# A change to a kernel

A Trainium2 kernel in raw Bass. Each change is traced through the code before it is run; then its result is given, and at the end why.

## The inputs

From the reference program:

~~~python
kernel_name = 'mk_conv_attn_hybrid_d4_conv_nchw128_r4_ca248a'
~~~

The reference program's inputs, by name, type and shape:

~~~text
x: float32 [16, 32, 16, 16]
L0_conv_A: float32 [16, 16]
L0_conv_Bm: float32 [16, 64]
L0_conv_Cm: float32 [64, 16]
L0_conv_D: float32 [64]
L0_conv_W_in: float32 [64, 32]
L0_conv_b_in: float32 [64]
L0_conv_W_out: float32 [32, 64]
L0_conv_b_out: float32 [32]
L0_conv_gamma: float32 [32]
L0_conv_beta: float32 [32]
L1_conv_w1: float32 [16, 32]
L1_conv_b1: float32 [16]
L1_conv_a1: float32 []
L1_conv_w2: float32 [16, 32]
L1_conv_b2: float32 [16]
L1_conv_a2: float32 []
L1_conv_wa: float32 [32, 32]
L1_conv_ba: float32 [32]
L1_conv_aa: float32 []
L2_attn_wq: float32 [32, 32]
L2_attn_wk: float32 [32, 32]
L2_attn_wv: float32 [32, 32]
L2_attn_wo: float32 [32, 32]
L2_attn_lora_A_q: float32 [8, 32]
L2_attn_lora_B_q: float32 [32, 8]
L2_attn_lora_A_k: float32 [8, 32]
L2_attn_lora_B_k: float32 [32, 8]
L2_attn_lora_A_v: float32 [8, 32]
L2_attn_lora_B_v: float32 [32, 8]
L2_ffn_W: float32 [32, 32]
L2_ffn_V: float32 [32, 32]
L2_ffn_gamma: float32 [32]
L2_ffn_beta: float32 [32]
L3_attn_fwd_in_proj: float32 [32, 164]
L3_attn_fwd_conv_w: float32 [96, 4]
L3_attn_fwd_conv_b: float32 [96]
L3_attn_fwd_A_log: float32 [4]
L3_attn_fwd_dt_bias: float32 [4]
L3_attn_fwd_D: float32 [4]
L3_attn_fwd_norm_w: float32 [64]
L3_attn_fwd_out_proj: float32 [64, 32]
L3_attn_bwd_in_proj: float32 [32, 164]
L3_attn_bwd_conv_w: float32 [96, 4]
L3_attn_bwd_conv_b: float32 [96]
L3_attn_bwd_A_log: float32 [4]
L3_attn_bwd_dt_bias: float32 [4]
L3_attn_bwd_D: float32 [4]
L3_attn_bwd_norm_w: float32 [64]
L3_attn_bwd_out_proj: float32 [64, 32]
L3_ffn_ffn_w1: float32 [33, 19, 32, 128]
L3_ffn_ffn_b1: float32 [33, 19, 128]
L3_ffn_ffn_w2: float32 [33, 19, 128, 32]
L3_ffn_ffn_b2: float32 [33, 19, 32]
L3_ffn_wq: float32 [33, 19, 32, 32]
L3_ffn_wk: float32 [33, 19, 32, 32]
L3_ffn_wv: float32 [33, 19, 32, 32]
L3_ffn_wo: float32 [33, 19, 32, 32]
L3_ffn_attn_mask: bool [33, 19]
L3_ffn_ffn_mask: bool [33, 19]
~~~

## The kernel

This version passes the check below. Parts that the changes do not touch are left out, as marked.

~~~python
from contextlib import ExitStack
import numpy as np
import concourse.bass as bass
from concourse import mybir
ALU = mybir.AluOpType
ACT = mybir.ActivationFunctionType
F32 = mybir.dt.float32
BF16 = mybir.dt.bfloat16
U32 = mybir.dt.uint32
I32 = mybir.dt.int32
AX = mybir.AxisListType.X
P = 128
B, C, T = 16, 32, 256
G = P // C
J = B // G
N = J * T
HALF = N // 2
TT = T // P
HEADS = 4
HD = C // HEADS
E2 = 2 * C
NS = 16
PH = E2 // HEADS
K = 4
NB, NOPS, HID = 33, 19, 128
STEPS = 6
assert STEPS * STEPS >= NB
EPS = 1e-5
MASKED = -1e30
ROWS = 2 * G * HEADS
WEIGHTS = [
    ("ident", P), ("avg_c", P), ("avg_by_group", G), ("block", P), ("eps", 1), ("one", 1),
    ("L0_W_in", P), ("L0_BmT", P), ("L0_AT", P), ("L0_Cm", P), ("L0_W_outT", P),
    ("L0_D", 1), ("L0_b_in", 1), ("L0_W_inT", E2), ("L0_beta", 1), ("L0_gamma", 1), ("L0_b_out", 1),
    ("ones_row", HALF),
    ("L1_w1T", P), ("L1_w2T", P), ("L1_waT", P),
    ("L1_b1", 1), ("L1_b2", 1), ("L1_ba", 1), ("L1_a1", 1), ("L1_a2", 1), ("L1_aa", 1),
    ("neg_ident", P), ("ones32", C), ("group_mask", G),
    ("L2_wqT", P), ("L2_wkT", P), ("L2_wvT", P),
    ("L2_A_q", P), ("L2_A_k", P), ("L2_A_v", P), ("L2_B_qT", P), ("L2_B_kT", P), ("L2_B_vT", P),
    ("cos", T), ("sin", T), ("head_mask", G * HEADS), ("L2_wo_by_head", C),
# ... lines 42 to 48 left out
COL = {}
NW = 0
for _n, _w in WEIGHTS:
    COL[_n] = (NW, _w)
    NW += _w
CONSTS = [("identb", P), ("zeros", P), ("mask_above", P), ("mask_below", P), ("zeros2", P)]
CCOL = {}
NC = 0
# ... lines 57 to 59 left out
def hybrid_block(nc, x, weights, consts, w1, b1, w2, b2, wq, wk, wv, wo, attn_mask, ffn_mask, out, upto=99, dump=None):
    with ExitStack() as ctx:
        def sb(name, shape, dt=F32):
            return ctx.enter_context(nc.sbuf_tensor(name, shape, dt))
        class Signals(dict):
            def __missing__(self, what):
                self[what] = ctx.enter_context(nc.semaphore("s_" + what.replace(" ", "_")))
                return self[what]
        s = Signals()
        class Chain:
            def __init__(self, eng, sem):
                self.eng, self.sem, self.n = eng, sem, 0
            def __call__(self, ins):
                self.n += 1
                ins.then_inc(self.sem, 1)
                self.eng.wait_ge(self.sem, self.n)
        ps = ctx.enter_context(nc.psum_tensor("ps", [P, 8, HALF], F32))
        wsb = sb("wsb", [P, NW])
        csb = sb("csb", [P, NC], BF16)
        def W(name, rows=P):
            at, w = COL[name]
            return wsb[0:rows, at:at + w]
        def CB(name, rows=P):
            at, w = CCOL[name]
            return csb[0:rows, at:at + w]
        def CB_pair(first, second):
            assert CCOL[first][0] + CCOL[first][1] == CCOL[second][0]
            return csb[:, CCOL[first][0]:CCOL[second][0] + CCOL[second][1]]
        def banks(a, b):
            return ps[:, a:b, :].rearrange("p a b -> p (a b)")
        X = sb("X", [P, N])
# ... lines 91 to 93 left out
        xn = sb("xn", [P, N])
        u_w = sb("u_w", [P, P])
        g1 = sb("g1", [P, P])
        g2 = sb("g2", [P, P])
        d_wout = sb("d_wout", [E2, P])
        z_b = sb("z_b", [E2, 1])
        u_brow = sb("u_brow", [1, P])
        o_b = sb("o_b", [P, 1])
        st = sb("st", [P, J, T + 1])
        bn6 = sb("bn6", [P, J, 6])
        mv = sb("mv", [P, J, 2])
        rstd = sb("rstd", [P, J])
        prob = sb("prob", [P, 2, 3 * HALF])
        prob6 = prob[:].rearrange("p a (b c) -> p (a b) c", c=HALF)
        oat = sb("oat", [P, N])
        lora = sb("lora", [P, 3, P])
        den = sb("den", [P, N])
        vt = sb("vt", [P, J * TT, P])
        arena = sb("arena", [P, 29696])
        class Arena:
            def __init__(self):
                self.at = 0
            def __call__(self, *dims):
                n = int(np.prod(dims))
                v = arena[:, self.at:self.at + n]
                self.at += n
                assert self.at <= 29696
                names = " ".join("abcd"[:len(dims)])
                if len(dims) == 1:
                    return v
                return v.rearrange(f"p ({names}) -> p {names}", **dict(zip("abcd", dims)))
        at = Arena()
        pr = at(3, N)
# ... lines 127 to 130 left out
        at = Arena()
# ... lines 132 to 139 left out
        fst = sb("fst", [P, 8])
        at = Arena()
# ... lines 142 to 165 left out
        Xj = X[:].rearrange("p (j t) -> p j t", j=J)
        def halves(t):
            return [t[:, h * HALF:(h + 1) * HALF] for h in range(2)]
        def norm_tensor(pe, n):
            for h in range(2):
                pe.wait_ge(s["X ready"], n + 1)
                nc.tensor.matmul(ps[:, h, :], W("avg_c"), halves(X)[h], start=True, stop=True).then_inc(s["mean"], 1)
            for h in range(2):
                pe.wait_ge(s["squares"], 2 * n + h + 1)
                for jt in range(h * 4, h * 4 + 4):
                    mm = nc.tensor.matmul(ps[:, h, jt * G:(jt + 1) * G], sq[:, jt * P:(jt + 1) * P], W("avg_by_group"),
                                          start=True, stop=True)
                mm.then_inc(s["variance"], 1)
            for h in range(2):
                pe.wait_ge(s["1/sigma"], 2 * n + h + 1)
                for jt in range(h * 4, h * 4 + 4):
                    mm = nc.tensor.matmul(ps[:, 2 + h, (jt % 4) * P:(jt % 4 + 1) * P],
                                          sq[:, jt * P:(jt + 1) * P], W("ident"),
                                          start=True, stop=True)
                mm.then_inc(s["1/sigma rows"], 1)
        def norm_vector(dve, n):
            for h in range(2):
                dve.wait_ge(s["mean"], 2 * n + h + 1)
                nc.vector.tensor_tensor(halves(xc)[h], halves(X)[h], ps[:, h, :], ALU.subtract).then_inc(s["centred"], 1)
            for h in range(2):
                dve.wait_ge(s["sigma"], 2 * n + h + 1)
                cols = sigma[:, h * 4 * G:(h + 1) * 4 * G]
                nc.vector.reciprocal(cols, cols).then_inc(s["1/sigma by token"], 1)
                dve.wait_ge(s["1/sigma by token"], 2 * n + h + 1)
                nc.vector.tensor_copy(halves(sq)[h].rearrange("p (a c) -> p a c", c=C),
                                      cols.unsqueeze(2).to_broadcast([P, 4 * G, C])).then_inc(s["1/sigma"], 1)
            for h in range(2):
                dve.wait_ge(s["1/sigma rows"], 2 * n + h + 1)
                nc.vector.tensor_tensor(halves(xn)[h], halves(xc)[h], ps[:, 2 + h, :], ALU.mult).then_inc(s["normalised"], 1)
        def norm_scalar(act, n):
            act.preload_act_table(ACT.Sqrt)
            for h in range(2):
                act.wait_ge(s["centred"], 2 * n + h + 1)
                nc.scalar.activation(halves(sq)[h], halves(xc)[h], ACT.Square).then_inc(s["squares"], 1)
            for h in range(2):
                act.wait_ge(s["variance"], 2 * n + h + 1)
                cols = slice(h * 4 * G, (h + 1) * 4 * G)
                nc.scalar.activation(sigma[:, cols], ps[:, h, cols], ACT.Sqrt, bias=W("eps")).then_inc(s["sigma"], 1)
        def recur_tensor(pe, n, wt, states):
            for t in range(T):
                pe.wait_ge(s["state"], n * T + t + 1)
                nc.tensor.matmul(ps[:, t // P, :].rearrange("p (j t) -> p j t", j=J)[:, :, t % P], wt, states[:, :, t],
                                 start=False, stop=True, skip_group_check=True).then_inc(s["pre-state"], 1)
        def recur_scalar(act, n, func, states):
            for t in range(T):
                act.wait_ge(s["pre-state"], n * T + t + 1)
                nc.scalar.activation(states[:, :, t + 1], ps[:, t // P, :].rearrange("p (j t) -> p j t", j=J)[:, :, t % P],
                                     func).then_inc(s["state"], 1)
        def gate(dve, link, d, j):
            dve.wait_ge(s["M products"], 3 * B * d + 12 * (j + 1))
            link(nc.vector.scalar_tensor_tensor(yg[:, j, :], xf[:, j, :], W(("fwd", "bwd")[d] + "_D"), ps[:, 6 + j % 2, :],
                                                ALU.mult, ALU.add))
            dve.wait_ge(s["M z"], 4 * (d + 1))
            nc.vector.tensor_tensor(yg[:, j, :], yg[:, j, :], zf[:, j, :], ALU.mult).then_inc(s["M y"], 1)
        def decay_part(link, d, part):
            rows, dst = cs[ROWS * d:ROWS * (d + 1), :, :], c3[ROWS * part:ROWS * (part + 1), :, :]
            link(nc.vector.tensor_copy(dst, rows))
            if part < 2:
                link(nc.vector.tensor_tensor(rows, rows, dst, ALU.subtract))
        def decay_operand(d, k):
            sums = c3[:, :, 1 - d:1 - d + T]
            if k < G:
                return nc.vector.tensor_scalar(key_side[d][k // 2][:, k % 2, :].rearrange("p (j t) -> p j t", j=J), sums,
                                               W("key_rows")[:, k:k + 1], W("query_ones")[:, k:k + 1], ALU.mult, ALU.add)
            h = k - G
            return nc.vector.tensor_scalar(query_side[d][:, h, :].rearrange("p (j t) -> p j t", j=J), sums,
                                           W("query_rows")[:, h:h + 1], W("key_minus_ones")[:, h:h + 1], ALU.mult, ALU.add)
        at = Arena()
# ... lines 239 to 286 left out
                            eng.reg_load(at, acting[0:1, bass.ds(after, 1)])
        M_BLOCKS = (((0, 0), (0, 1), (1, 1)), ((0, 0), (1, 0), (1, 1)))
        block = ctx.enter_context(nc.Block())
        @block.sync
        def _(sp):
            sp.dma_start(Xj, xr).then_inc(s["x loaded"], 16)
            sp.dma_start(wsb[:], weights).then_inc(s["weights loaded"], 16)
            sp.dma_start(csb[:], consts).then_inc(s["consts loaded"], 16)
            sp.dma_start(masks[:, 0, :], attn_mask.rearrange("(a n) o -> a (n o)", a=1)).then_inc(s["masks loaded"], 16)
            sp.dma_start(masks[:, 1, :], ffn_mask.rearrange("(a n) o -> a (n o)", a=1)).then_inc(s["masks loaded"], 16)
            if upto >= 4:
                sp.wait_ge(s["M weights"], 1)
                sp.wait_ge(s["normalised"], 8)
                for i in range(K):
                    for g in range(G):
                        sp.dma_start(xs[C * i:C * i + C, :, g, K - 1 - i:K - 1 - i + T],
                                     xn[C * g:C * g + C, :].rearrange("p (j t) -> p j t", j=J)).then_inc(s["M stack"], 16)
            if upto < 99:
                sp.wait_ge(s["stage done"], 1)
                if dump == "X":
                    sp.dma_start(out.rearrange("(j g) c h w -> (g c) j (h w)", g=G), Xj).then_inc(s["stored"], 16)
                sp.wait_ge(s["stored"], 16)
                return
            sp.wait_ge(s["normalised"], 10)
            def attention(i, op, n):
                for m, w in enumerate((wq, wk, wv, wo)):
                    sp.dma_start(w4[:, m, :], w[bass.ds(i, 1), bass.ds(op, 1), :, :].rearrange("a b c d -> (a b) c d")
                                 .to_broadcast([G, C, C])).then_inc(s["R attention weights"], 16)
            def feed_forward(i, op, n):
                at = (bass.ds(i, 1), bass.ds(op, 1))
                sp.dma_start(w1s, w1[at[0], at[1], :, :].rearrange("a b c d -> (a b) c d").to_broadcast([G, C, HID]))\
                    .then_inc(s["R ffn weights"], 16)
                sp.dma_start(b1s, b1[at[0], at[1], :].rearrange("a b (c d) -> (a b c) d", d=1)).then_inc(s["R ffn weights"], 16)
                sp.dma_start(w2s, w2[at[0], at[1], :, :].rearrange("a b c d -> (a b c) d")).then_inc(s["R ffn weights"], 16)
                sp.dma_start(b2s, b2[at[0], at[1], :].rearrange("a b (c d) -> (a b) c d", d=1).to_broadcast([G, C, 1]))\
                    .then_inc(s["R ffn weights"], 16)
            routed("sync", sp, attention, feed_forward, lambda n: None)
            sp.wait_ge(s["X ready"], 6)
            sp.dma_start(out.rearrange("(j g) c h w -> (g c) j (h w)", g=G), Xj).then_inc(s["stored"], 16)
            sp.wait_ge(s["stored"], 16)
        @block.tensor
        def _(pe):
            pe.wait_ge(s["weights loaded"], 16)
            nc.tensor.matmul(ps[:, 4, 0:P], W("L0_W_in", E2), W("L0_BmT", E2), start=True, stop=True)
            nc.tensor.matmul(ps[:, 4, P:2 * P], W("L0_Cm", E2), W("L0_W_outT", E2), start=True, stop=True)
            nc.tensor.matmul(ps[0:E2, 5, 0:1], W("L0_W_inT", C), W("L0_beta", C), start=True, stop=True).then_inc(s["L0 folds"], 1)
            pe.wait_ge(s["L0 z bias"], 1)
            nc.tensor.matmul(ps[:, 4, 2 * P:3 * P], W("L0_W_in", E2), d_wout[:], start=True, stop=True)
            nc.tensor.matmul(ps[0:1, 5, P:2 * P], z_b[:], W("L0_BmT", E2), start=True, stop=True)
            nc.tensor.matmul(ps[:, 5, 1:2], d_wout[:], z_b[:], start=True, stop=True).then_inc(s["L0 folds"], 1)
            for i, w in enumerate("qkv"):
                mm = nc.tensor.matmul(ps[:, 6, i * P:(i + 1) * P], W("L2_A_" + w, HD), W(f"L2_B_{w}T", HD), start=True, stop=True)
            mm.then_inc(s["lora products"], 1)
            norm_tensor(pe, 0)
            pe.wait_ge(s["L0 weights"], 1)
            pe.wait_ge(s["normalised"], 2)
            xnj = xn[:].rearrange("p (j t) -> p j t", j=J)
            for tc in range(TT):
                nc.tensor.matmul(ps[:, tc, :], u_w[:], xnj[:, :, tc * P:(tc + 1) * P], start=True, stop=False)
                mm = nc.tensor.matmul(ps[:, tc, :], u_brow[:], W("ones_row", 1), start=False, stop=True)
            pe.wait_ge(s["start state"], 1)
            recur_tensor(pe, 0, W("L0_AT"), st)
            pe.wait_ge(s["state"], T + 1)
            for h in range(2):
                nc.tensor.matmul(ps[:, 2 + h, :], g1[:], st[:, 2 * h:2 * h + 2, 1:T + 1], start=True, stop=False)
                nc.tensor.matmul(ps[:, 2 + h, :], g2[:], halves(xn)[h], start=False, stop=True).then_inc(s["L0 out"], 1)
            pe.wait_ge(s["gn done"], 1)
            for i, w in enumerate(("L1_w1T", "L1_w2T", "L1_waT")):
                for h in range(2):
                    nc.tensor.matmul(ps[:, 2 * i + h, :], W(w), halves(xn)[h], start=True, stop=True).then_inc(s["L1 proj"], 1)
            pe.wait_ge(s["L1 prelu"], 3)
            for jt in range(J * TT):
# ... lines 359 to 446 left out
            def project(b):
                j, g = b // G, b % G
                pe.wait_ge(s["L2 attended"], b + 1)
                nc.tensor.matmul(ps[C * g:C * g + C, 6 + j // 2, (j % 2) * T:(j % 2 + 1) * T], W("L2_wo_by_head"),
                                 oat[:, g * T:(g + 1) * T], start=True, stop=True).then_inc(s["L2 out"], 1)
# ... lines 452 to 500 left out
            norm_tensor(pe, 2)
            pe.wait_ge(s["normalised"], 6)
            for h in range(2):
                nc.tensor.matmul(ps[:, 4 + h, :], W("F_WT"), halves(xn)[h], start=True, stop=True).then_inc(s["F proj"], 1)
            pe.wait_ge(s["F row stats"], 1)
            nc.tensor.matmul(ps[:, 6, 0:2], W("avg_g"), fst[:, 0:2], start=True, stop=True).then_inc(s["F stats"], 1)
            pe.wait_ge(s["F input"], 1)
            for tc in range(TT):
                nc.tensor.matmul(ps[:, tc, :], W("ident"), xnj[:, :, tc * P:(tc + 1) * P], start=True, stop=True)
            recur_tensor(pe, 1, W("F_VT"), st)
            if upto == 3:
                return
            norm_tensor(pe, 3)
            pe.wait_ge(s["normalised"], 8)
            for h in range(2):
                mm = nc.tensor.matmul(ps[0:2 * ROWS, 4 + h, :], W("M_dtW"), halves(xn)[h], start=True, stop=True)
            mm.then_inc(s["M dt proj"], 1)
            def project_x(d):
                off = (K - 1) * d
                for gp in range(2):
                    for h in range(2):
                        for gl in range(2):
                            mm = nc.tensor.matmul(ps[E2 * gl:E2 * (gl + 1), 2 * gp + h, :], wx[:, d, :],
                                                  xs[:, 2 * h:2 * h + 2, 2 * gp + gl, off:off + T], start=True, stop=True)
                        mm.then_inc(s["M x proj"], 1)
            def project_z(d):
                for gp in range(2):
                    for h in range(2):
                        nc.tensor.matmul(ps[:, 2 * gp + h, :], W(("fwd", "bwd")[d] + "_z")[:, gp * P:(gp + 1) * P], halves(xn)[h],
                                         start=True, stop=True).then_inc(s["M z proj"], 1)
            def project_out(d):
                pe.wait_ge(s["M squares"], J * (d + 1))
                for bank, lhs, rhs, done in ((4, W("avg_e"), zf, s["M mean squares"]), (6, wout[:, d, :], yg, s["M out"])):
                    for h in range(2):
                        for gp in range(2):
                            mm = nc.tensor.matmul(ps[2 * C * gp:2 * C * (gp + 1), bank + h, :], lhs,
                                                  rhs[:, 2 * h:2 * h + 2, gp * T:(gp + 1) * T], start=True, stop=True)
                        mm.then_inc(done, 1)
            project_z(0)
            pe.wait_ge(s["M weights"], 1)
            pe.wait_ge(s["M stack"], 16 * K * G)
            pe.wait_ge(s["M z"], 4)
# ... lines 543 to 684 left out
            def feed_forward(i, op, n):
                pe.wait_ge(s["R ffn weights"], n * 64 + 64)
                for k in range(2 * G + 1):
                    if k < 2 * G:
# ... lines 689 to 691 left out
                        if k < G:
                            pe.wait_ge(s["R first weights spread"], n * G + (k + 1))
                        nc.tensor.matmul(ps[:, k % 4, :], w1z[:, k % G, :], halves(xn)[k // G], start=True, stop=True)\
                            .then_inc(s["R hidden"], 1)
# ... lines 696 to 700 left out
                            .then_inc(s["R ffn out"], 1)
            routed("tensor", pe, attention, feed_forward, lambda n: None)
        @block.scalar
        def _(act):
            norm_scalar(act, 0)
            act.preload_act_table(ACT.Tanh)
            act.wait_ge(s["X ready"], 1)
            nc.scalar.activation(st[:, :, 0:1], X[:, 0:J].rearrange("p (j t) -> p j t", t=1), ACT.Copy, scale=0.0).then_inc(s["state"], 1)
            recur_scalar(act, 0, ACT.Tanh, st)
            act.wait_ge(s["gn stats"], 1)
            nc.scalar.activation(rstd[:], mv[:, :, 1], ACT.Sqrt, bias=W("eps")).then_inc(s["gn sigma"], 1)
            for i, bias in enumerate(("L1_b1", "L1_b2", "L1_ba")):
                act.wait_ge(s["L1 proj"], 2 * i + 2)
                nc.scalar.activation(pr[:, i, :], ps[:, 2 * i:2 * i + 2, :].rearrange("p a b -> p (a b)"), ACT.Identity,
                                     bias=W(bias)).then_inc(s["L1 biased"], 1)
            act.wait_ge(s["values turned"], 1)
            nc.scalar.activation(vt[:].rearrange("p a b -> p (a b)"), ps[:, 6:8, :].rearrange("p a b -> p (a b)"),
                                 ACT.Copy).then_inc(s["values by token"], 1)
            for b in range(B):
                act.wait_ge(s["L1 scores T"], b + 1)
# ... lines 721 to 726 left out
            act.wait_ge(s["L2 proj"], 5)
            nc.scalar.activation(oat[:], banks(0, 2), ACT.Copy).then_inc(s["L2 values"], 1)
            act.wait_ge(s["L2 rotated"], 2)
            for gh in range(8, G * HEADS):
# ... lines 731 to 734 left out
            for b in range(B):
                if b >= 2:
                    act.wait_ge(s["L2 pv"], b - 1)
                act.wait_ge(s["L2 scores T"], 2 * b + 1)
                nc.scalar.activation(prob[:, b % 2, 0:2 * HALF], banks(0, 2), ACT.Exp, scale=HD ** -0.5).then_inc(s["L2 exp"], 1)
                act.wait_ge(s["L2 scores T"], 2 * b + 2)
                nc.scalar.activation(prob[:, b % 2, 2 * HALF:3 * HALF], ps[:, 2, :], ACT.Exp, scale=HD ** -0.5)\
                    .then_inc(s["L2 exp"], 1)
            if upto == 2:
                return
            norm_scalar(act, 2)
            act.wait_ge(s["F variance"], 1)
            nc.scalar.activation(fst[:, 3:4], fst[:, 3:4], ACT.Sqrt, bias=W("eps")).then_inc(s["F sigma"], 1)
            act.preload_act_table(ACT.Sigmoid)
            recur_scalar(act, 1, ACT.Sigmoid, st)
            if upto == 3:
                return
            norm_scalar(act, 3)
            rows = 2 * ROWS
            act.wait_ge(s["M dt steps"], 1)
            nc.scalar.activation(drow[0:rows, 1, :], drow[0:rows, 1, :], ACT.Exp).then_inc(s["M dt exp"], 1)
            nc.scalar.activation(fst[0:rows, 4:5], W("M_A_log", rows), ACT.Exp).then_inc(s["M dt exp"], 1)
            act.wait_ge(s["M dt exp"], 1)
            nc.scalar.activation(drow[0:rows, 1, :], drow[0:rows, 1, :], ACT.Ln, bias=W("one", rows)).then_inc(s["M dt log"], 1)
            act.preload_act_table(ACT.Silu)
            def gates(d):
                for k in range(4):
                    gp, h = k // 2, k % 2
                    act.wait_ge(s["M z proj"], 4 * d + k + 1)
                    nc.scalar.activation(zf[:, 2 * h:2 * h + 2, gp * T:(gp + 1) * T],
                                         ps[:, k, :].rearrange("p (j t) -> p j t", j=2), ACT.Silu).then_inc(s["M z"], 1)
            def sigmas(d):
                for h in range(2):
                    act.wait_ge(s["M mean squares"], 2 * d + h + 1)
                    if d == 1:
                        act.wait_ge(s["M forward added"], 1)
                    nc.scalar.activation(halves(oat)[h], ps[:, 4 + h, :], ACT.Sqrt, bias=W("eps")).then_inc(s["M sigma"], 1)
            def squares(d, j):
                act.wait_ge(s["M y"], J * d + j + 1)
                nc.scalar.activation(zf[:, j, :], yg[:, j, :], ACT.Square).then_inc(s["M squares"], 1)
# ... lines 775 to 810 left out
            def attention(i, op, n):
                for m, dst in enumerate((rq[:, 0, :], rq[:, 1, :], oat[:])):
                    act.wait_ge(s["R proj"], n * 3 + (m + 1))
                    nc.scalar.activation(dst, banks(2 * m, 2 * m + 2), ACT.Copy).then_inc(s["R copied"], 1)
                act.wait_ge(s["R values turned"], n + 1)
                nc.scalar.activation(vt[:].rearrange("p a b -> p (a b)"), banks(6, 8), ACT.Copy).then_inc(s["R values by token"], 1)
                for b in range(B):
                    act.wait_ge(s["R scores T"], n * B + (b + 1))
                    if b >= 2:
                        act.wait_ge(s["R pv"], n * B + (b - 1))
                    nc.scalar.activation(prob[:, b % 2, 0:HALF], ps[:, b % 4, :], ACT.Exp, scale=C ** -0.5).then_inc(s["R exp"], 1)
            def feed_forward(i, op, n):
                act.preload_act_table(ACT.Relu)
                act.wait_ge(s["R ffn weights"], n * 64 + 64)
                for k in range(0, 2 * G, 2):
                    act.wait_ge(s["R hidden"], n * 8 + (k + 1))
                    nc.scalar.activation(hidden[:, k, :], ps[:, k % 4, :], ACT.Relu, bias=b1s).then_inc(s["R relu scalar"], 1)
            routed("scalar", act, attention, feed_forward, lambda n: None)
        @block.vector
        def _(dve):
            link = Chain(dve, s["vector step"])
            dve.wait_ge(s["x loaded"], 16)
            nc.vector.memset(mbx[:].rearrange("p a b c -> p (a b c)"), 0.0).then_inc(s["X ready"], 1)
            dve.wait_ge(s["weights loaded"], 16)
            nc.vector.tensor_scalar(d_wout[:], W("L0_W_outT", E2), W("L0_D", E2), None, ALU.mult).then_inc(s["L0 d_wout"], 1)
            dve.wait_ge(s["L0 folds"], 1)
            nc.vector.tensor_tensor(z_b[:], W("L0_b_in", E2), ps[0:E2, 5, 0:1], ALU.add).then_inc(s["L0 d_wout"], 1)
            dve.wait_ge(s["L0 d_wout"], 2)
            nc.vector.scalar_tensor_tensor(u_w[:], ps[:, 4, 0:P], W("L0_gamma"), W("block"), ALU.mult, ALU.mult)
            nc.vector.tensor_tensor(g1[:], W("block"), ps[:, 4, P:2 * P], ALU.mult).then_inc(s["L0 z bias"], 1)
            dve.wait_ge(s["L0 folds"], 2)
            nc.vector.scalar_tensor_tensor(g2[:], ps[:, 4, 2 * P:3 * P], W("L0_gamma"), W("block"), ALU.mult, ALU.mult)
            nc.vector.tensor_copy(u_brow[:], ps[0:1, 5, P:2 * P])
            nc.vector.tensor_tensor(o_b[:], W("L0_b_out"), ps[:, 5, 1:2], ALU.add).then_inc(s["L0 weights"], 1)
            dve.wait_ge(s["lora products"], 1)
            nc.vector.tensor_copy(lora[:].rearrange("p a b -> p (a b)"), ps[:, 6, 0:3 * P])
            norm_vector(dve, 0)
            nc.vector.tensor_copy(mv[:, 0, :], X[:, 0:2]).then_inc(s["start state"], 1)
            dve.wait_ge(s["masks loaded"], 32)
            either = flags.rearrange("p n o -> p (n o)")[:, 0:NB * NOPS]
            link(nc.vector.tensor_tensor(acting[:, 0:NB * NOPS], masks[:, 0, :], masks[:, 1, :], ALU.max))
            link(nc.vector.tensor_copy(either, acting[:, 0:NB * NOPS]))
            link(nc.vector.memset(flags[:, NB, :], float(NB)))
            for i in reversed(range(NB)):
                link(nc.vector.scalar_tensor_tensor(skipped[:], flags[:, i + 1, :], -float(i), flags[:, i, :], ALU.add, ALU.mult))
                link(nc.vector.tensor_tensor(flags[:, i, :], flags[:, i + 1, :], skipped[:], ALU.subtract))
            link(nc.vector.tensor_copy(acting[:], flags.rearrange("p n o -> p (n o)")))
            for h in range(2):
                dve.wait_ge(s["L0 out"], h + 1)
                link(nc.vector.scalar_tensor_tensor(halves(X)[h], ps[:, 2 + h, :], o_b[:], halves(X)[h], ALU.add, ALU.add))
            for j in range(J):
                ins = nc.vector.bn_stats(bn6[:, j, :], Xj[:, j, :])
            link(ins)
            for j in range(J):
                ins = nc.vector.bn_aggr(mv[:, j, :], bn6[:, j, :])
            ins.then_inc(s["gn stats"], 1)
            dve.wait_ge(s["gn sigma"], 1)
            link(nc.vector.reciprocal(rstd[:], rstd[:]))
            for j in range(J):
                ins = nc.vector.tensor_scalar(xn[:, j * T:(j + 1) * T], Xj[:, j, :], mv[:, j, 0:1], rstd[:, j:j + 1],
                                              ALU.subtract, ALU.mult)
            ins.then_inc(s["gn done"], 1)
            for i, (bias, a) in enumerate((("L1_b1", "L1_a1"), ("L1_b2", "L1_a2"), ("L1_ba", "L1_aa"))):
                dve.wait_ge(s["L1 biased"], i + 1)
                link(nc.vector.tensor_scalar(pm[:, i, :], pr[:, i, :], 0.0, W(a), ALU.min, ALU.mult))
                nc.vector.scalar_tensor_tensor(pm[:, i, :], pr[:, i, :], 0.0, pm[:, i, :], ALU.max, ALU.add)\
# ... lines 877 to 890 left out
            for h in range(2):
# ... lines 892 to 895 left out
                ins = nc.vector.tensor_tensor(X[:, cols], X[:, cols], oat[:, cols], ALU.add)
            ins.then_inc(s["X ready"], 1)
            if upto == 1:
                dve.wait_ge(s["X ready"], 2)
                nc.vector.memset(bn6[:, 0, 0:1], 0.0).then_inc(s["stage done"], 1)
                return
# ... lines 902 to 947 left out
            for h in range(2):
                dve.wait_ge(s["L2 out"], B // 2 * (h + 1))
                ins = nc.vector.tensor_tensor(halves(X)[h], halves(X)[h], ps[:, 6 + h, :], ALU.add)
            ins.then_inc(s["X ready"], 1)
            if upto == 2:
                dve.wait_ge(s["X ready"], 3)
                nc.vector.memset(bn6[:, 0, 0:1], 0.0).then_inc(s["stage done"], 1)
                return
# ... lines 956 to 965 left out
            link(nc.vector.tensor_tensor(fst[:, 4:5], fst[:, 2:3], fst[:, 2:3], ALU.mult))
            nc.vector.tensor_tensor(fst[:, 3:4], fst[:, 3:4], fst[:, 4:5], ALU.subtract).then_inc(s["F variance"], 1)
            dve.wait_ge(s["F sigma"], 1)
            link(nc.vector.reciprocal(fst[:, 3:4], fst[:, 3:4]))
            link(nc.vector.tensor_tensor(fst[:, 5:6], fst[:, 3:4], W("F_gamma"), ALU.mult))
            link(nc.vector.tensor_tensor(fst[:, 6:7], fst[:, 2:3], fst[:, 5:6], ALU.mult))
            link(nc.vector.tensor_tensor(fst[:, 6:7], W("F_beta"), fst[:, 6:7], ALU.subtract))
            nc.vector.tensor_scalar(xn[:], banks(4, 6), fst[:, 5:6], fst[:, 6:7], ALU.mult, ALU.add).then_inc(s["F input"], 1)
            nc.vector.memset(wbc.rearrange("p a b c -> p (a b c)"), 0.0)
            nc.vector.memset(xs[:, :, :, 0:K - 1], 0.0)
            link(nc.vector.memset(xs[:, :, :, T:T + K - 1], 0.0))
            nc.vector.memset(xdt.rearrange("p a g h e -> p (a g h e)"), 0.0)
            nc.vector.memset(c3[3 * ROWS:P, :, :], 0.0)
            for d, name in enumerate(("fwd", "bwd")):
                nc.vector.tensor_tensor(wx[:, d, :], W(name + "_proj")[:, 0:E2], W(name + "_taps")[:, 0:E2], ALU.mult)
                nc.vector.tensor_tensor(wbc[:, d, :, 0:NS], W(name + "_proj")[:, E2:].rearrange("p (a b) -> p a b", a=2),
                                        W(name + "_taps")[:, E2:].rearrange("p (a b) -> p a b", a=2), ALU.mult)
                ins = nc.vector.tensor_scalar(wout[:, d, :], W(name + "_out"), W(name + "_norm"), None, ALU.mult)
            ins.then_inc(s["M weights"], 1)
            dve.wait_ge(s["state"], 2 * T + 1)
            nc.vector.tensor_tensor(Xj, Xj, st[:, :, 1:T + 1], ALU.add).then_inc(s["X ready"], 1)
            if upto == 3:
                dve.wait_ge(s["X ready"], 4)
                nc.vector.memset(bn6[:, 0, 0:1], 0.0).then_inc(s["stage done"], 1)
                return
            norm_vector(dve, 3)
            rows = 2 * ROWS
# ... lines 993 to 1015 left out
            for d, name in enumerate(("fwd", "bwd")):
                if d == 1:
                    dve.wait_ge(s["M out"], 2)
                    nc.vector.tensor_copy(projected, banks(6, 8)).then_inc(s["M out saved"], 1)
                dve.wait_ge(s["M dt by token"], 1)
                for q in range(4):
# ... lines 1022 to 1075 left out
            def pick(n):
                nc.vector.transpose(h0[:], xn[0:C, 0:C]).then_inc(picks, 1)
                dve.wait_ge(picks, n * 3 + 1)
                dve.sem_inc(s["vector pick step"], 1)
                nc.vector.max(best[:], h0[0:1, 0:NOPS]).then_inc(picks, 1)
                dve.wait_ge(picks, n * 3 + 2)
                dve.sem_inc(s["vector pick step"], 1)
                nc.vector.max_index(op_at[:], best[:], h0[0:1, 0:NOPS]).then_inc(picks, 1)
                dve.wait_ge(picks, n * 3 + 3)
                nc.vector.memset(h0[0:1, 0:1], 0.0).then_inc(s["op picked"], 1)
# ... lines 1086 to 1132 left out
            routed("vector", dve, attention, feed_forward, pick)
            nc.vector.tensor_tensor(X[:], X[:], xn[:], ALU.add).then_inc(s["X ready"], 1)
def _grouped(w):
    out = np.zeros((P, P), np.float32)
    for g in range(G):
        out[C * g:C * g + w.shape[0], C * g:C * g + w.shape[1]] = w
    return out
def _slots(v):
    out = np.zeros(v.shape[:-1] + (G, C), np.float32)
    out[..., :, :v.shape[-1]] = v[..., None, :]
    return out.reshape(v.shape[:-1] + (P,))
def _pack(a):
    w = np.zeros((P, NW), np.float32)
    def put(name, v):
        at, width = COL[name]
        v = np.asarray(v, np.float32)
        if v.ndim == 1:
            v = v[:, None]
        assert v.shape[1] == width, (name, v.shape)
        w[:v.shape[0], at:at + width] = v
# ... lines 1153 to 1155 left out
    put("block", _grouped(np.ones((C, C))))
    put("avg_c", _grouped(np.full((C, C), 1.0 / C)))
    put("avg_by_group", np.repeat(np.eye(G), C, axis=0) / C)
    put("avg_g", np.tile(np.eye(C), (G, G)) / G)
    put("eps", np.full(P, EPS))
    put("one", np.ones(P))
    put("ones_row", np.ones((1, HALF)))
    put("ones32", np.ones((P, C)))
    put("group_mask", np.repeat(np.eye(G), C, axis=0))
    put("head_mask", np.repeat(np.eye(G * HEADS), HD, axis=0))
    by_head = np.zeros((HEADS, C, C), np.float32)
    for h in range(HEADS):
        by_head[h, h * HD:(h + 1) * HD] = a["L2_attn_wo"].T[h * HD:(h + 1) * HD]
    put("L2_wo_by_head", by_head.reshape(P, C))
    put("L0_W_in", np.tile(a["L0_conv_W_in"], (1, G)))
# ... lines 1171 to 1173 left out
    put("L0_W_outT", np.tile(a["L0_conv_W_out"].T, (1, G)))
# ... lines 1175 to 1178 left out
    put("L0_gamma", np.tile(a["L0_conv_gamma"], G))
    put("L0_b_out", np.tile(a["L0_conv_b_out"], G))
# ... lines 1181 to 1189 left out
    for n in "qkv":
        put(f"L2_A_{n}", np.tile(a["L2_attn_lora_A_" + n], (1, G)))
        put(f"L2_B_{n}T", np.tile(a["L2_attn_lora_B_" + n].T, (1, G)))
    freq = (1.0 / np.float32(10000.0) ** (np.arange(0, HD, 2, dtype=np.float32) / HD)).astype(np.float32)
    angle = np.arange(T, dtype=np.float32)[:, None] * freq[None, :]
    put("cos", np.tile(np.repeat(np.cos(angle), 2, axis=1).T, (P // HD, 1)))
    put("sin", np.tile(np.repeat(np.sin(angle), 2, axis=1).T, (P // HD, 1)))
    put("F_WT", _grouped(a["L2_ffn_W"].T))
    put("F_VT", _grouped(a["L2_ffn_V"].T))
    put("F_gamma", np.tile(a["L2_ffn_gamma"], G))
    put("F_beta", np.tile(a["L2_ffn_beta"], G))
    dtw, dtb, alog = (np.zeros(n + (2, 2, G, HEADS), np.float32) for n in ((P,), (), ()))
    for d, name in enumerate(("fwd", "bwd")):
        m = {k: a[f"L3_attn_{name}_{k}"] for k in ("in_proj", "conv_w", "conv_b", "A_log", "dt_bias", "D", "norm_w", "out_proj")}
        taps = m["conv_w"].T if d == 0 else m["conv_w"].T[::-1]
        put(name + "_proj", np.tile(m["in_proj"][:, E2:2 * E2 + 2 * NS], (K, 1)))
# ... lines 1206 to 1210 left out
        put(name + "_bx", np.tile(m["conv_b"][:E2], 2))
        put(name + "_bB", _slots(m["conv_b"][E2:E2 + NS]))
        put(name + "_bC", _slots(m["conv_b"][E2 + NS:]))
        put(name + "_D", np.tile(np.repeat(m["D"], PH), 2))
        put(name + "_norm", np.tile(m["norm_w"], 2))
# ... lines 1216 to 1225 left out
    use, group, head = (v.reshape(-1) for v in np.meshgrid(range(2), range(G), range(HEADS), indexing="ij"))
    of_group, of_head = group[:, None] == np.arange(G), head[:, None] == np.arange(HEADS)
    for name, v in (("key_rows", of_group * use[:, None]), ("query_ones", of_group * (1 - use[:, None])),
                    ("query_rows", of_head * (1 - use[:, None])), ("key_minus_ones", -1 * of_head * use[:, None])):
        put(name, np.tile(v, (3, 1)))
    put("avg_e", np.repeat(np.repeat(np.eye(2), E2, axis=0), C, axis=1) / E2)
    return w
def _pack_consts(dtype):
    c = np.zeros((P, NC), np.float32)
    def put(name, v):
        at, width = CCOL[name]
        c[:v.shape[0], at:at + width] = v
    r = np.arange(P)
    put("identb", np.eye(P))
    put("mask_above", np.where(r[None, :] > r[:, None], MASKED, 0))
    put("mask_below", np.where(r[None, :] < r[:, None], MASKED, 0))
    return c.astype(dtype)
def _words(mask):
    padded = np.zeros(mask.shape + (4,), np.uint8)
    padded[..., 0] = mask.view(np.uint8)
    return padded.view(np.int32)[..., 0]
def kernel(**inputs):
# ... lines 1248 to 1260 left out
    args = {k: nc.dram_tensor(k, v.shape, mybir.dt.from_np(v.dtype), kind="ExternalInput").ap() for k, v in arrays.items()}
    args["out"] = nc.dram_tensor("out", (B, C, 16, 16), F32, kind="ExternalOutput").ap()
# ... lines 1263 to 1265 left out
~~~

## The check

Each version is built for the chip and then run in the instruction-level simulator with its race detector on. The run must end, and the outputs must be finite and agree with the reference within bounds. A version can fail by a data race, a semaphore race, a deadlock, NaN or inf, wrong values, a read of memory that it has not written, or a refusal by the build. The simulator fills memory that was never written with NaN and refuses most reads of bytes that still belong to an earlier tile.

## Change 1, to the kernel above

~~~diff
--- before.py
+++ after.py
@@ -23,6 +23,10 @@
 PH = E2 // HEADS
 K = 4
 NB, NOPS, HID = 33, 19, 128
+ARENA = 29696
+BANKS = 8
+STEP_BANK = HALF // B
+assert BANKS * STEP_BANK == T
 STEPS = 6
 assert STEPS * STEPS >= NB
 EPS = 1e-5
@@ -32,7 +36,6 @@
     ("ident", P), ("avg_c", P), ("avg_by_group", G), ("block", P), ("eps", 1), ("one", 1),
     ("L0_W_in", P), ("L0_BmT", P), ("L0_AT", P), ("L0_Cm", P), ("L0_W_outT", P),
     ("L0_D", 1), ("L0_b_in", 1), ("L0_W_inT", E2), ("L0_beta", 1), ("L0_gamma", 1), ("L0_b_out", 1),
-    ("ones_row", HALF),
     ("L1_w1T", P), ("L1_w2T", P), ("L1_waT", P),
     ("L1_b1", 1), ("L1_b2", 1), ("L1_ba", 1), ("L1_a1", 1), ("L1_a2", 1), ("L1_aa", 1),
     ("neg_ident", P), ("ones32", C), ("group_mask", G),
@@ -97,9 +100,8 @@
         g2 = sb("g2", [P, P])
         d_wout = sb("d_wout", [E2, P])
         z_b = sb("z_b", [E2, 1])
-        u_brow = sb("u_brow", [1, P])
+        u_b = sb("u_b", [P, 1])
         o_b = sb("o_b", [P, 1])
-        st = sb("st", [P, J, T + 1])
         bn6 = sb("bn6", [P, J, 6])
         mv = sb("mv", [P, J, 2])
         rstd = sb("rstd", [P, J])
@@ -109,7 +111,8 @@
         lora = sb("lora", [P, 3, P])
         den = sb("den", [P, N])
         vt = sb("vt", [P, J * TT, P])
-        arena = sb("arena", [P, 29696])
+        arena = sb("arena", [P, ARENA])
+        states = arena[:, ARENA - B * (T + 1):].rearrange("p (g j t) -> p g j t", g=G, j=J)
         class Arena:
             def __init__(self):
                 self.at = 0
@@ -117,7 +120,7 @@
                 n = int(np.prod(dims))
                 v = arena[:, self.at:self.at + n]
                 self.at += n
-                assert self.at <= 29696
+                assert self.at <= ARENA
                 names = " ".join("abcd"[:len(dims)])
                 if len(dims) == 1:
                     return v
@@ -206,16 +209,48 @@
                 act.wait_ge(s["variance"], 2 * n + h + 1)
                 cols = slice(h * 4 * G, (h + 1) * 4 * G)
                 nc.scalar.activation(sigma[:, cols], ps[:, h, cols], ACT.Sqrt, bias=W("eps")).then_inc(s["sigma"], 1)
-        def recur_tensor(pe, n, wt, states):
+        xnj = xn[:].rearrange("p (j t) -> p j t", j=J)
+        def bank_fill(n, k, g, rows, w_in):
+            mm = nc.tensor.matmul(ps[0:rows, k, g * P:(g + 1) * P], w_in[:, C * g:C * g + rows],
+                                  xnj[:, :, STEP_BANK * k:STEP_BANK * (k + 1)], start=(g == 0), stop=True, skip_group_check=True)
+            if g == G - 1:
+                mm.then_inc(s["bank filled"], 1)
+        def bank_out(k, g, rows, w_out):
+            mm = nc.tensor.matmul(ps[C * g:C * g + C, k, 0:P], w_out, states[0:rows, g, :, STEP_BANK * k + 1:STEP_BANK * (k + 1) + 1],
+                                  start=True, stop=True)
+            if g == G - 1:
+                mm.then_inc(s["bank out"], 1)
+        def step_columns(k, rows, t):
+            return ps[0:rows, k, :].rearrange("p (b t) -> p b t", t=STEP_BANK)[:, :, t]
+        def recur_tensor(pe, n, rows, w_in, w_state, w_out):
             for t in range(T):
-                pe.wait_ge(s["state"], n * T + t + 1)
-                nc.tensor.matmul(ps[:, t // P, :].rearrange("p (j t) -> p j t", j=J)[:, :, t % P], wt, states[:, :, t],
+                k, r = t // STEP_BANK, t % STEP_BANK
+                if r == 0 and n == 0:
+                    pe.wait_ge(s["bank biased"], k + 1)
+                if t > 0:
+                    pe.wait_ge(s["state"], n * T + t)
+                nc.tensor.matmul(step_columns(k, rows, r), w_state, states[0:rows, :, :, t].rearrange("p g j -> p (g j)"),
                                  start=False, stop=True, skip_group_check=True).then_inc(s["pre-state"], 1)
-        def recur_scalar(act, n, func, states):
+                if k > 0 and r in (4, 7, 10, 13):
+                    bank_out(k - 1, (r - 4) // 3, rows, w_out)
+                if k < BANKS - 1 and r in (17, 20, 23, 26):
+                    if n == 0 and k + 1 == 6 and r == 17:
+                        pe.wait_ge(s["L0 skip added"], 2)
+                    if n == 1 and STEP_BANK * (k + 1) == P and r == 17:
+                        pe.wait_ge(s["F input"], 2)
+                    bank_fill(n, k + 1, (r - 17) // 3, rows, w_in)
+            pe.wait_ge(s["state"], (n + 1) * T)
+            for g in range(G):
+                bank_out(BANKS - 1, g, rows, w_out)
+        def recur_scalar(act, n, rows, func):
             for t in range(T):
                 act.wait_ge(s["pre-state"], n * T + t + 1)
-                nc.scalar.activation(states[:, :, t + 1], ps[:, t // P, :].rearrange("p (j t) -> p j t", j=J)[:, :, t % P],
-                                     func).then_inc(s["state"], 1)
+                nc.scalar.activation(states[0:rows, :, :, t + 1].rearrange("p g j -> p (g j)"),
+                                     step_columns(t // STEP_BANK, rows, t % STEP_BANK), func).then_inc(s["state"], 1)
+        def add_bank_out(dve, n, k):
+            dve.wait_ge(s["bank out"], BANKS * n + k + 1)
+            cols = Xj[:, :, STEP_BANK * k:STEP_BANK * (k + 1)]
+            return nc.vector.tensor_tensor(cols, cols, ps[:, k, 0:P].rearrange("p (j t) -> p j t", j=J), ALU.add)
         def gate(dve, link, d, j):
             dve.wait_ge(s["M products"], 3 * B * d + 12 * (j + 1))
             link(nc.vector.scalar_tensor_tensor(yg[:, j, :], xf[:, j, :], W(("fwd", "bwd")[d] + "_D"), ps[:, 6 + j % 2, :],
@@ -290,7 +325,9 @@
         @block.sync
         def _(sp):
             sp.dma_start(Xj, xr).then_inc(s["x loaded"], 16)
-            sp.dma_start(wsb[:], weights).then_inc(s["weights loaded"], 16)
+            l0 = COL["L1_w1T"][0]
+            sp.dma_start(wsb[:, 0:l0], weights[:, 0:l0]).then_inc(s["L0 weights loaded"], 16)
+            sp.dma_start(wsb[:, l0:], weights[:, l0:]).then_inc(s["weights loaded"], 16)
             sp.dma_start(csb[:], consts).then_inc(s["consts loaded"], 16)
             sp.dma_start(masks[:, 0, :], attn_mask.rearrange("(a n) o -> a (n o)", a=1)).then_inc(s["masks loaded"], 16)
             sp.dma_start(masks[:, 1, :], ffn_mask.rearrange("(a n) o -> a (n o)", a=1)).then_inc(s["masks loaded"], 16)
@@ -326,30 +363,26 @@
             sp.wait_ge(s["stored"], 16)
         @block.tensor
         def _(pe):
-            pe.wait_ge(s["weights loaded"], 16)
+            pe.wait_ge(s["L0 weights loaded"], 16)
             nc.tensor.matmul(ps[:, 4, 0:P], W("L0_W_in", E2), W("L0_BmT", E2), start=True, stop=True)
             nc.tensor.matmul(ps[:, 4, P:2 * P], W("L0_Cm", E2), W("L0_W_outT", E2), start=True, stop=True)
             nc.tensor.matmul(ps[0:E2, 5, 0:1], W("L0_W_inT", C), W("L0_beta", C), start=True, stop=True).then_inc(s["L0 folds"], 1)
             pe.wait_ge(s["L0 z bias"], 1)
             nc.tensor.matmul(ps[:, 4, 2 * P:3 * P], W("L0_W_in", E2), d_wout[:], start=True, stop=True)
-            nc.tensor.matmul(ps[0:1, 5, P:2 * P], z_b[:], W("L0_BmT", E2), start=True, stop=True)
+            nc.tensor.matmul(ps[:, 5, 2:3], W("L0_BmT", E2), z_b[:], start=True, stop=True)
             nc.tensor.matmul(ps[:, 5, 1:2], d_wout[:], z_b[:], start=True, stop=True).then_inc(s["L0 folds"], 1)
+            norm_tensor(pe, 0)
+            pe.wait_ge(s["L0 weights"], 1)
+            pe.wait_ge(s["normalised"], 2)
+            for g in range(G):
+                bank_fill(0, 0, g, NS, u_w[:])
+            for h in range(2):
+                nc.tensor.matmul(ps[:, 6 + h, :], g2[:], halves(xn)[h], start=True, stop=True).then_inc(s["L0 skip"], 1)
+            recur_tensor(pe, 0, NS, u_w[:], W("L0_AT", NS)[:, 0:NS], g1[0:NS, 0:C])
+            pe.wait_ge(s["weights loaded"], 16)
             for i, w in enumerate("qkv"):
                 mm = nc.tensor.matmul(ps[:, 6, i * P:(i + 1) * P], W("L2_A_" + w, HD), W(f"L2_B_{w}T", HD), start=True, stop=True)
             mm.then_inc(s["lora products"], 1)
-            norm_tensor(pe, 0)
-            pe.wait_ge(s["L0 weights"], 1)
-            pe.wait_ge(s["normalised"], 2)
-            xnj = xn[:].rearrange("p (j t) -> p j t", j=J)
-            for tc in range(TT):
-                nc.tensor.matmul(ps[:, tc, :], u_w[:], xnj[:, :, tc * P:(tc + 1) * P], start=True, stop=False)
-                mm = nc.tensor.matmul(ps[:, tc, :], u_brow[:], W("ones_row", 1), start=False, stop=True)
-            pe.wait_ge(s["start state"], 1)
-            recur_tensor(pe, 0, W("L0_AT"), st)
-            pe.wait_ge(s["state"], T + 1)
-            for h in range(2):
-                nc.tensor.matmul(ps[:, 2 + h, :], g1[:], st[:, 2 * h:2 * h + 2, 1:T + 1], start=True, stop=False)
-                nc.tensor.matmul(ps[:, 2 + h, :], g2[:], halves(xn)[h], start=False, stop=True).then_inc(s["L0 out"], 1)
             pe.wait_ge(s["gn done"], 1)
             for i, w in enumerate(("L1_w1T", "L1_w2T", "L1_waT")):
                 for h in range(2):
@@ -505,9 +538,9 @@
             pe.wait_ge(s["F row stats"], 1)
             nc.tensor.matmul(ps[:, 6, 0:2], W("avg_g"), fst[:, 0:2], start=True, stop=True).then_inc(s["F stats"], 1)
             pe.wait_ge(s["F input"], 1)
-            for tc in range(TT):
-                nc.tensor.matmul(ps[:, tc, :], W("ident"), xnj[:, :, tc * P:(tc + 1) * P], start=True, stop=True)
-            recur_tensor(pe, 1, W("F_VT"), st)
+            for g in range(G):
+                bank_fill(1, 0, g, C, W("ident"))
+            recur_tensor(pe, 1, C, W("ident"), W("F_VT", C)[:, 0:C], W("ident", C)[:, 0:C])
             if upto == 3:
                 return
             norm_tensor(pe, 3)
@@ -704,9 +737,7 @@
         def _(act):
             norm_scalar(act, 0)
             act.preload_act_table(ACT.Tanh)
-            act.wait_ge(s["X ready"], 1)
-            nc.scalar.activation(st[:, :, 0:1], X[:, 0:J].rearrange("p (j t) -> p j t", t=1), ACT.Copy, scale=0.0).then_inc(s["state"], 1)
-            recur_scalar(act, 0, ACT.Tanh, st)
+            recur_scalar(act, 0, NS, ACT.Tanh)
             act.wait_ge(s["gn stats"], 1)
             nc.scalar.activation(rstd[:], mv[:, :, 1], ACT.Sqrt, bias=W("eps")).then_inc(s["gn sigma"], 1)
             for i, bias in enumerate(("L1_b1", "L1_b2", "L1_ba")):
@@ -746,7 +777,7 @@
             act.wait_ge(s["F variance"], 1)
             nc.scalar.activation(fst[:, 3:4], fst[:, 3:4], ACT.Sqrt, bias=W("eps")).then_inc(s["F sigma"], 1)
             act.preload_act_table(ACT.Sigmoid)
-            recur_scalar(act, 1, ACT.Sigmoid, st)
+            recur_scalar(act, 1, C, ACT.Sigmoid)
             if upto == 3:
                 return
             norm_scalar(act, 3)
@@ -830,8 +861,9 @@
         def _(dve):
             link = Chain(dve, s["vector step"])
             dve.wait_ge(s["x loaded"], 16)
+            nc.vector.memset(states[:, :, :, 0:1], 0.0)
             nc.vector.memset(mbx[:].rearrange("p a b c -> p (a b c)"), 0.0).then_inc(s["X ready"], 1)
-            dve.wait_ge(s["weights loaded"], 16)
+            dve.wait_ge(s["L0 weights loaded"], 16)
             nc.vector.tensor_scalar(d_wout[:], W("L0_W_outT", E2), W("L0_D", E2), None, ALU.mult).then_inc(s["L0 d_wout"], 1)
             dve.wait_ge(s["L0 folds"], 1)
             nc.vector.tensor_tensor(z_b[:], W("L0_b_in", E2), ps[0:E2, 5, 0:1], ALU.add).then_inc(s["L0 d_wout"], 1)
@@ -840,12 +872,19 @@
             nc.vector.tensor_tensor(g1[:], W("block"), ps[:, 4, P:2 * P], ALU.mult).then_inc(s["L0 z bias"], 1)
             dve.wait_ge(s["L0 folds"], 2)
             nc.vector.scalar_tensor_tensor(g2[:], ps[:, 4, 2 * P:3 * P], W("L0_gamma"), W("block"), ALU.mult, ALU.mult)
-            nc.vector.tensor_copy(u_brow[:], ps[0:1, 5, P:2 * P])
+            nc.vector.tensor_copy(u_b[:], ps[:, 5, 2:3])
             nc.vector.tensor_tensor(o_b[:], W("L0_b_out"), ps[:, 5, 1:2], ALU.add).then_inc(s["L0 weights"], 1)
-            dve.wait_ge(s["lora products"], 1)
-            nc.vector.tensor_copy(lora[:].rearrange("p a b -> p (a b)"), ps[:, 6, 0:3 * P])
             norm_vector(dve, 0)
-            nc.vector.tensor_copy(mv[:, 0, :], X[:, 0:2]).then_inc(s["start state"], 1)
+            def bias_bank(k):
+                dve.wait_ge(s["bank filled"], k + 1)
+                nc.vector.tensor_scalar(ps[0:NS, k, :], ps[0:NS, k, :], u_b[0:NS], None, ALU.add).then_inc(s["bank biased"], 1)
+            bias_bank(0)
+            for h in range(2):
+                dve.wait_ge(s["L0 skip"], h + 1)
+                nc.vector.scalar_tensor_tensor(halves(X)[h], ps[:, 6 + h, :], o_b[:], halves(X)[h], ALU.add, ALU.add)\
+                    .then_inc(s["L0 skip added"], 1)
+            dve.wait_ge(s["L0 skip added"], 2)
+            bias_bank(1)
             dve.wait_ge(s["masks loaded"], 32)
             either = flags.rearrange("p n o -> p (n o)")[:, 0:NB * NOPS]
             link(nc.vector.tensor_tensor(acting[:, 0:NB * NOPS], masks[:, 0, :], masks[:, 1, :], ALU.max))
@@ -855,15 +894,20 @@
                 link(nc.vector.scalar_tensor_tensor(skipped[:], flags[:, i + 1, :], -float(i), flags[:, i, :], ALU.add, ALU.mult))
                 link(nc.vector.tensor_tensor(flags[:, i, :], flags[:, i + 1, :], skipped[:], ALU.subtract))
             link(nc.vector.tensor_copy(acting[:], flags.rearrange("p n o -> p (n o)")))
-            for h in range(2):
-                dve.wait_ge(s["L0 out"], h + 1)
-                link(nc.vector.scalar_tensor_tensor(halves(X)[h], ps[:, 2 + h, :], o_b[:], halves(X)[h], ALU.add, ALU.add))
+            for k in range(BANKS):
+                if k > 0:
+                    add_bank_out(dve, 0, k - 1)
+                if 0 < k < BANKS - 1:
+                    bias_bank(k + 1)
+            link(add_bank_out(dve, 0, BANKS - 1))
             for j in range(J):
                 ins = nc.vector.bn_stats(bn6[:, j, :], Xj[:, j, :])
             link(ins)
             for j in range(J):
                 ins = nc.vector.bn_aggr(mv[:, j, :], bn6[:, j, :])
             ins.then_inc(s["gn stats"], 1)
+            dve.wait_ge(s["lora products"], 1)
+            nc.vector.tensor_copy(lora[:].rearrange("p a b -> p (a b)"), ps[:, 6, 0:3 * P])
             dve.wait_ge(s["gn sigma"], 1)
             link(nc.vector.reciprocal(rstd[:], rstd[:]))
             for j in range(J):
@@ -970,7 +1014,11 @@
             link(nc.vector.tensor_tensor(fst[:, 5:6], fst[:, 3:4], W("F_gamma"), ALU.mult))
             link(nc.vector.tensor_tensor(fst[:, 6:7], fst[:, 2:3], fst[:, 5:6], ALU.mult))
             link(nc.vector.tensor_tensor(fst[:, 6:7], W("F_beta"), fst[:, 6:7], ALU.subtract))
-            nc.vector.tensor_scalar(xn[:], banks(4, 6), fst[:, 5:6], fst[:, 6:7], ALU.mult, ALU.add).then_inc(s["F input"], 1)
+            for tc in range(TT):
+                cols = slice(tc * P, (tc + 1) * P)
+                nc.vector.tensor_scalar(xn[:].rearrange("p (j t) -> p j t", j=J)[:, :, cols],
+                                        banks(4, 6).rearrange("p (j t) -> p j t", j=J)[:, :, cols], fst[:, 5:6], fst[:, 6:7],
+                                        ALU.mult, ALU.add).then_inc(s["F input"], 1)
             nc.vector.memset(wbc.rearrange("p a b c -> p (a b c)"), 0.0)
             nc.vector.memset(xs[:, :, :, 0:K - 1], 0.0)
             link(nc.vector.memset(xs[:, :, :, T:T + K - 1], 0.0))
@@ -982,8 +1030,9 @@
                                         W(name + "_taps")[:, E2:].rearrange("p (a b) -> p a b", a=2), ALU.mult)
                 ins = nc.vector.tensor_scalar(wout[:, d, :], W(name + "_out"), W(name + "_norm"), None, ALU.mult)
             ins.then_inc(s["M weights"], 1)
-            dve.wait_ge(s["state"], 2 * T + 1)
-            nc.vector.tensor_tensor(Xj, Xj, st[:, :, 1:T + 1], ALU.add).then_inc(s["X ready"], 1)
+            for k in range(BANKS):
+                ins = add_bank_out(dve, 1, k)
+            ins.then_inc(s["X ready"], 1)
             if upto == 3:
                 dve.wait_ge(s["X ready"], 4)
                 nc.vector.memset(bn6[:, 0, 0:1], 0.0).then_inc(s["stage done"], 1)
@@ -1159,7 +1208,6 @@
     put("avg_g", np.tile(np.eye(C), (G, G)) / G)
     put("eps", np.full(P, EPS))
     put("one", np.ones(P))
-    put("ones_row", np.ones((1, HALF)))
     put("ones32", np.ones((P, C)))
     put("group_mask", np.repeat(np.eye(G), C, axis=0))
     put("head_mask", np.repeat(np.eye(G * HEADS), HD, axis=0))
~~~

### Trace

1. The diff, hunk by hunk.
- Constants: `ARENA`, `BANKS = 8`, `STEP_BANK = HALF // B` = 512/16 = 32; 8·32 = 256 = T.
- Weights: `ones_row` dropped, later columns shift.
- SBUF: `u_brow` becomes `u_b` [P,1]; `st` goes; `states` is the last 16·257 = 4112 columns of `arena`, from column 25584.
- Helpers: `bank_fill`, `bank_out`, `step_columns`, new `recur_*`, `add_bank_out`; semaphores "bank filled", "bank biased", "bank out"; all eight banks.
- Sync: weight load split at `L1_w1T`, semaphores "L0 weights loaded" and "weights loaded".
- Tensor: u bias as a column in bank 5; skip in banks 6 and 7; lora products move after recurrence 0; F recurrence by bank.
- Scalar: the start-state copy goes, so "state" counts T per recurrence.
- Vector: zero memset of `states`, bank biases, skip add, per-bank adds, lora copy moved after "gn stats", F input in two halves.

2. Shapes of a fill. `ps[0:rows, k, g*P:(g+1)*P]` has 128 columns; the moving `xnj[:, :, 32k:32k+32]` has 4·32 = 128. For g=0, `start=True` clears the bits of bank k on quadrant 0; g=1..3 find clear bits and overwrite. The step view puts (g,j,t) at column 128g+32j+t, and `states[..., t]` gives 16 columns in the same g,j order with stride 257. The step matmul then finds set bits and adds. The Trainium skill's PSUM page says a VectorE write leaves the bits alone, so an in-place `bias_bank` keeps the add valid. Fill, bias and step agree.

3. Are group-0 operands enough for all groups? Rows now hold one group's states, with groups along columns. `W("L0_AT", NS)[:, 0:NS]` is 16×16, `g1[0:NS, 0:C]` is 16×32, and output partitions `C*g` start at 0/32/64/96. `u_b = BmT.T @ z_b` is a 64-row contraction into [128,1], and rows 0:16 are used. The packing of `L0_AT` is in left-out lines. Nothing visible contradicts it.

4. State counts. At t=0 the PE waits only on "bank biased" 1, which the vector engine raises after its memset of column 0. At t=1 it waits "state" ≥ 1, raised by step 0; at t=255, ≥ 255; then `(n+1)*T` = 256 before the last outputs. For n=1, t=1 needs 257. Scalar step t waits "pre-state" n·256+t+1. These meet exactly.

5. Can the PE and vector engine lock each other? Bank 1 is filled at r=17,20,23,26 of bank 0. Vector's `bias_bank(1)` precedes the mask chain, so t=32 proceeds. In the later loop k=1 waits "bank out" 1 (t=45) and "bank filled" 3 (t=58), and t=64 needs "bank biased" 3. At k=6 it adds bank 5, then biases bank 7; k=7 adds bank 6; after the loop it adds bank 7, waiting "bank out" 8, raised after state 256. PE's "L0 skip added" ≥ 2 before filling bank 6 is raised earlier. No cycle.

6. Does the output matmul clobber preactivations still needed? `bank_out(k-1)` is first issued at t=32k+4 after "state" ≥ 32k+4, so every scalar read of bank k-1 is over. Its vector read waits "bank out". Closed within the recurrence.

7. Weight split. Names up to `L0_b_out` and `eps` lie before `L1_w1T`. Scalar's `W("eps")` in norm 0 follows "variance", which the PE raises after its "L0 weights loaded" wait. `L1_b1` follows "L1 proj", behind PE's "weights loaded" 16, and vector's `L1_a1` follows "L1 biased". Each load has its own semaphore, so intermediate counts do not mix.

8. Reuse of banks on entry. Banks 0..3 of norm 0 are drained by "normalised" 2. Banks 4 and 5 are read by the vector engine before "L0 weights" 1. Banks 6 and 7 hold the skip; the fill of 6 waits "L0 skip added" 2, which covers 7 also.

9. Reuse on exit. After the recurrence the PE issues `bank_out(7, ...)`, waits "weights loaded" 16, a DMA long done, then writes `ps[:, 6, i * P:(i + 1) * P]`, columns 0:384 of bank 6. The last reader of bank 6 is vector's `add_bank_out(dve, 0, 6)`, reading `ps[:, 6, 0:P]` on all partitions. What makes the PE wait for that read?
- The PE's last wait on the vector engine is "bank biased" 8 at t=224, raised by `bias_bank(7)`.
- The vector order is add 5, bias 7, then add 6. So "bank biased" 8 comes before the read of bank 6.
- "bank out" 7, raised at t=237, permits that read; it does not report it finished.
- "state" 256 comes from the scalar engine, whose recurrence waits only on "pre-state".
- "gn done" is waited after the lora matmuls.

No chain runs from the read to the write. The intervening PE steps, t=238 to 255, give time but no order.

10. Correction to a possible relief: moving the lora copy on the vector engine after "gn stats" orders only the copy, not the PE's matmuls; "lora products" runs the other way. The old code wrote bank 6 before the recurrence, where no per-bank output lived. The write and read overlap in the same bytes, columns 0:128 of bank 6, on all four quadrants. The PSUM page states that the hardware does not arbitrate a TensorE write against a VectorE access of one bank and quadrant.

11. Recurrence 1. F's projection is read from banks 4 and 5 in two halves; the fill of bank 4 at t=113 waits "F input" 2, and early fills need only the first 128 times, ready at "F input" 1. Afterwards `norm_tensor(pe, 3)` waits "X ready" 4, raised after all eight adds, so the exit there is closed, unlike recurrence 0.

12. `states` in the arena. Column 0 must stay zero until recurrence 1, and vector's memsets of `xs`, `wbc`, `xdt`, `c3` run during it. Their placements are in left-out lines, so no overlap is asserted.

13. X updates. The skip add is waited at 2 before the per-bank adds, whose columns are disjoint; the last is linked before `bn_stats`. `xn` is rewritten only after "bank filled" 8 was waited.

14. Weighing. The unordered pair in bank 6 is present on every run: PE lora write against vector's read of bank 6's output. Values would likely come out right by timing, but a detector following semaphore order should report it. The remaining doubt is the arena placement, and whether the detector demands an order where timing separates the accesses. The forecast is a data race on PSUM bank 6 at the end of recurrence 0.

Verdict before the run: it fails with a data race (chance of passing: 12 in 100).

### Result

The version failed with a data race.

~~~text
PsumBankConflict: PSUM bank conflict (core 0): PE WRITE(ps) and the earlier DVE READ(ps) both use PSUM bank 6, partitions 0-31, and nothing orders them: the earlier instruction is DVE instruction #104 and engine PE is only synchronized with DVE instructions through #103.
Prior Instruction I-6411 : DVE TensorTensor wait:S[s_bank_out]>=7 out=[dt.float32@X_set+192:[[1024, 128], [256, 4], [1, 32]]] in=[dt.float32@X_set+192:[[1024, 128], [256, 4], [1, 32]], dt.float32@ps_set+3072:[[4096, 128], [1, 128]]] op=AluOpType.add 
Current Instruction I-865 :  PE Matmult wait:S[s_weights_loaded]>=16 out=[dt.float32@ps_set+3072:[[4096, 128], [1, 128]]] in=[dt.float32@wsb_set+2421:[[4932, 8], [1, 128]], dt.float32@wsb_set+2037:[[4932, 8], [1, 128]]] start_tensor_calc=True stop_tensor_calc=True tile_size=(32, 128) tile_position=(0, 0) 
~~~

## Trying a fix

Step 9 found this fault: DVE #104 is the `s_bank_out>=7` add reading bank 6, and #103 is `bias_bank(7)`, the last PE had observed before the lora `Matmult`. PE needs a post-add signal; "gn stats" supplies it before vector waits "lora products", whereas "gn done" would deadlock.

~~~diff
--- before.py
+++ after.py
@@ -381,4 +381,5 @@
             recur_tensor(pe, 0, NS, u_w[:], W("L0_AT", NS)[:, 0:NS], g1[0:NS, 0:C])
             pe.wait_ge(s["weights loaded"], 16)
+            pe.wait_ge(s["gn stats"], 1)
             for i, w in enumerate("qkv"):
                 mm = nc.tensor.matmul(ps[:, 6, i * P:(i + 1) * P], W("L2_A_" + w, HD), W(f"L2_B_{w}T", HD), start=True, stop=True)
~~~

"gn stats" is raised once, by the last `bn_aggr`, after all eight adds, so reaching 1 orders the reads of banks 6 and 7 before the lora writes. Its raising needs only PE work issued before the new wait, so no cycle forms. The remaining risk is a second fault that the first hid, chiefly an overlap of `states` with other arena views whose placement is left out, or column 0 of `states` no longer being zero in recurrence 1. Chance of passing: 77 in 100.

The patched version passed the check.

The pass confirms that "gn stats" orders the PE behind the bank 6 add and does not deadlock; the patched version was not run on a chip. It is a cure. The wait also covers the bank 7 add and the `bn_stats` and `bn_aggr` work, so the lora matmuls can no longer overlap these. Moving the product and its copy to bank 0, whose add the PE already knows finished from "bank biased" 3, would likely keep that overlap. The forecast's doubts about arena offsets were guesses at left-out lines.

## Why change 1 failed

The rule: before another engine writes a PSUM bank, it must be ordered, by its own wait or by a chain of waits, after the last access there in the same quadrants; a signal that starts that access is not enough. It comes from the check's message, and the Trainium skill's PSUM page says that such accesses are not arbitrated. Before the change, program order put these matmuls ahead of recurrence 0. Whether steps t=238 to 255 always part the pair on a chip is not run.

The trace in hindsight. Step 9 decided it, and step 10 rightly denied that moving the lora copy helps. Step 9's "a DMA long done" and step 14's "Values would likely come out right by timing" were guesses. Steps 3 and 12 rested on left-out lines, the `L0_AT` packing and the arena offsets; the patched version keeps both, so under this check neither spoils the result. Step 14's doubt whether the detector demands order despite timing is settled: it does. The trace named no second fault, and the run of the patched version showed none.

To carry over. When a matmul is moved behind a loop that hands PSUM banks to another engine, find for its target bank the last access by that engine and a wait of the PE, direct or through a third engine, that a signal attached to that access, or to a later compute instruction or drain of that engine, must satisfy; a signal that starts the access does not count.
